# A change to a kernel

A Trainium2 kernel in raw Bass. Each change is traced through the code before it is run; then its result is given, and at the end why.

## The inputs

From the reference program:

~~~python
kernel_name = 'mk_perceiver_d1_seqx_r2_9a9650'
~~~

The reference program's inputs, by name, type and shape:

~~~text
x: float32 [16, 64, 512]
ctx_768: float32 [16, 1601, 384]
L0_xattn_ln1_g: float32 [512]
L0_xattn_ln1_b: float32 [512]
L0_xattn_ln2_g: float32 [384]
L0_xattn_ln2_b: float32 [384]
L0_xattn_Wq: float32 [512, 512]
L0_xattn_bq: float32 [512]
L0_xattn_Wk: float32 [384, 512]
L0_xattn_bk: float32 [512]
L0_xattn_Wv: float32 [384, 512]
L0_xattn_bv: float32 [512]
L0_xattn_Wo: float32 [512, 512]
L0_xattn_bo: float32 [512]
L0_attn_Wq: float32 [512, 512]
L0_attn_bq: float32 [512]
L0_attn_Wk: float32 [512, 512]
L0_attn_bk: float32 [512]
L0_attn_Wv: float32 [512, 512]
L0_attn_bv: float32 [512]
L0_attn_Wo: float32 [512, 512]
L0_attn_bo: float32 [512]
L0_attn_rel_emb: float32 [1023, 32]
L0_ffn_W1: float32 [2048, 512]
L0_ffn_b1: float32 [2048]
L0_ffn_W2: float32 [512, 2048]
L0_ffn_b2: float32 [512]
~~~

## The kernel

This version passes the check below. Parts that the changes do not touch are left out, as marked.

~~~python
from contextlib import ExitStack
import concourse.bass as bass
from concourse import mybir
F32 = mybir.dt.float32
F16 = mybir.dt.float16
BF16 = mybir.dt.bfloat16
ALU = mybir.AluOpType
ACT = mybir.ActivationFunctionType
AX = mybir.AxisListType
P = 128
def build_program(nc, A, out):
    B, L, D = A["x"].shape
    _, S, DC = A["ctx_768"].shape
    E = A["L0_xattn_Wq"].shape[1]
    ROWS = B * L
    NT = ROWS // P
    KD, KC, KE = D // P, DC // P, E // P
    FT = S // P
    TAIL = S - FT * P
    NJ = FT + 1
    NP = B // 2
    CH = 4
    NCH = (NJ + CH - 1) // CH
    NL = (NJ + 1) // 2
# ... lines 25 to 30 stand in the diff
    with ctx:
        def sb(name, shape, dt=F32):
            return ctx.enter_context(nc.sbuf_tensor(name, shape, dt))
        def sem(name):
            return ctx.enter_context(nc.semaphore(name))
        bank = [ctx.enter_context(nc.psum_tensor(f"bank{i}", [P, 512], F32)) for i in range(2)]
        s_ps = ctx.enter_context(nc.psum_tensor("s_ps", [P, 2048], F32))
        scores_ps = [s_ps[:, 0:1024], s_ps[:, 1024:2048]]
        u_ps = ctx.enter_context(nc.psum_tensor("u_ps", [P, 512], F32))
        max_ps = ctx.enter_context(nc.psum_tensor("max_ps", [P, 512], F32))
        ones_f = sb("ones_f", [P, P])
        ident_f = sb("ident_f", [P, P])
# ... lines 43 to 45 left out
        VEC = {}
# ... lines 47 to 52 left out
        NVEC = rows
# ... lines 54 to 61 left out
        t_vec = sb("t_vec", [P, KE])
        u_const = sb("u_const", [P, KC])
        c_const = sb("c_const", [P, 1])
# ... lines 65 to 68 left out
        def carve(at, shape, dt=F32):
            size = 1
            for n in shape[1:]:
                size *= n
            size *= mybir.dt.size(dt)
            assert at % 4 == 0 and at + size <= AREA, (at, size)
            v = area[0:shape[0], at // 4:(at + size + 3) // 4]
            v = v if dt == F32 else v.bitcast(dt)
            if len(shape) > 2:
                letters = "abcde"[:len(shape) - 1]
                v = v.rearrange(f"p ({' '.join(letters)}) -> p {' '.join(letters)}", **{l: n for l, n in zip(letters[1:], shape[2:])})
            return v, at + (size + 3) // 4 * 4
        at = 0
        wq, at = carve(at, [P, KD, E])
        wk, at = carve(at, [P, KC, E])
        wqT, at = carve(at, [P, KE, D])
        wkT, at = carve(at, [P, KE, DC + 1])
        wqk, at = carve(at, [P, KD, DC + 1])
# ... lines 87 to 90 left out
        vec_rows, _ = carve(at, [NVEC, P])
        xwvo, at = carve(at, [P, KC, D])
# ... lines 93 to 96 left out
        abv, _ = carve(at, [P, D])
        xvo_bias, at = carve(at, [P, D])
        F = A["L0_ffn_b1"].shape[0]
        KF = F // P
        H = D // A["L0_attn_rel_emb"].shape[1]
        DH = D // H
        HC = P // DH
        HP = H // 2
        REL = 2 * L
        MAXP = (A["L0_attn_rel_emb"].shape[0] + 1) // 2
# ... lines 107 to 112 stand in the diff
        small, at = carve(at, [P, 80])
        DENSE_BIG = at
# ... lines 115 to 121 left out
        a_sb, at = carve(at, [P, KC, ROWS])
# ... lines 123 to 126 left out
        pb, at = carve(at, [P, NK])
# ... lines 128 to 133 left out
        mx, at = carve(at, [P, NCH])
        mone, at = carve(at, [P, 1])
        mq, at = carve(at, [P, 1])
        ebias, at = carve(at, [P, 1])
        zs, at = carve(at, [P, 3])
        zt, at = carve(at, [P, 1])
        rz, at = carve(at, [P, 2])
        pT = yT_all[:, KC, :].rearrange("p (s k) -> p s k", k=P)
        NSLOT = ROWS // P
        at = 0
        awq, at = carve(at, [P, KD, D])
        awk, at = carve(at, [P, KD, D])
        awv, at = carve(at, [P, KD, D])
        awo, at = carve(at, [P, KD, D])
        cnat, at = carve(at, [P, DC])
        assert at <= DENSE_KEPT
        at = DENSE_BIG
        w1T, at = carve(at, [P, KD, F], F16)
        w2T, at = carve(at, [P, KF, D], F16)
        c2T, at = carve(at, [P, KC, P])
# ... lines 154 to 161 stand in the diff
        early_wraw = [carve(at + i * WPIECE * 4, [P, WPIECE])[0] for i in range(2)]
        ssb, at = carve(at, [P, H, L])
        psb, at = carve(at, [P, H, L])
        ptT, at = carve(at, [P, HP, P])
        ctxT, at = carve(at, [P, KD, P])
        zn, at = carve(at, [P, D])
        zh, at = carve(at, [P, KD, P], F16)
        zl, at = carve(at, [P, KD, P], F16)
        wneg, _ = carve(at, [P, WPIECE], F16)
        wter = [carve(at + (i + 1) * WPIECE * 2, [P, WPIECE], F16)[0] for i in range(3)]
        gf, at = carve(at, [P, KF, P])
        gh, at = carve(at, [P, KF, P], F16)
        gl, at = carve(at, [P, KF, P], F16)
        xb2, at = carve(at, [P, D])
        ot, at = carve(at, [P, D])
        xc, at = carve(at, [P, D])
        zc, at = carve(at, [P, D])
# ... lines 179 to 184 left out
        STAT1, MV1, VE1, RS1, STAT2, MV2, VE2, RS2 = 0, 6, 8, 9, 10, 16, 18, 19
        WSUM, WSCALE, WTHR, WNTHR, BMAX, FS, FINV, BEXP = 56, 28, 30, 32, 39, 40, 41, 42
# ... lines 187 to 192 stand in the diff
                    "wk_loaded xvo_loaded").split()
        names += ("ln_stat ln_aggr ln_var ln_rstd ln_done xT_ready yT_out").split()
        names += ("query_weights_ps query_weights_out crow_ps cq_products cq_sums cq_ready folded_ps a_ready xvo_ps "
# ... lines 196 to 200 left out
        names += ("dense_loaded rows_loaded abv_loaded zeros_done anti_ready small_ps b1_step b1_max_step "
                    "small_step small_done wsum_done wthr_ready neg_done ternary_done turned_w_ps turned_w_taken "
# ... lines 203 to 217 left out
        tb = [s_ps[:, 512 * i:512 * (i + 1)] for i in range(4)]
        xb3 = [bank[0], bank[1], max_ps]
        OUT_S = 3 * KE
        OUT_T = OUT_S + KE
# ... lines 222 to 240 left out
        def at_least(eng, semaphore, value):
            if not (isinstance(value, int) and value <= 0):
                eng.wait_ge(semaphore, value)
# ... lines 244 to 250 left out
        tbank = [bank[0], bank[1], s_ps[:, 1536:2048]]
        def wait_alone(eng, semaphore, value):
            eng.wait_ge(s["ident_ready"], 1)
            eng.wait_ge(semaphore, value)
        out_rows = out.rearrange("b l d -> (b l) d")
        def rows(t):
            return slice(t * P, (t + 1) * P) if isinstance(t, int) else bass.ds(t * P, P)
        def tile(t):
            return x_sb[:, t, :] if isinstance(t, int) else x_sb[:, bass.ds(t, 1), :].squeeze(1)
        def run_dense(eng, step):
# ... lines 261 to 267 stand in the diff
            step(NT + 1, False, False, True)
        block = ctx.enter_context(nc.Block())
        @block.sync
        def _(sp):
            sp.dma_start(wk[:, :, :], A["L0_xattn_Wk"].rearrange("(c p) e -> p c e", p=P)).then_inc(s["wk_loaded"], 16)
            sp.dma_start(wq[:, :, :], A["L0_xattn_Wq"].rearrange("(c p) e -> p c e", p=P)).then_inc(s["wq_loaded"], 16)
            for key, (r, n) in VEC.items():
                sp.dma_start(vec_rows[r:r + n, :], A["L0_" + key].rearrange("(c p) -> c p", p=P)).then_inc(s["vec_loaded"], 16)
            for t in range(NT):
                sp.dma_start(x_sb[:, t, :], A["x"].rearrange("b l d -> (b l) d")[t * P:(t + 1) * P, :]).then_inc(x_loaded[t // (NT // 2)], 16)
            def load_pair(p, k):
                b = p % 2
                for u in range(2):
                    if 2 * k < FT:
                        full = ctx_in[2 * p + u, 0:FT * P, :].rearrange("(p j) d -> p j d", j=FT)
                        sp.dma_start(raw[b][:, u, 2 * k:2 * k + 2, :], full[:, 2 * k:2 * k + 2, :]).then_inc(raw_loaded[b][k], 16)
                    else:
                        sp.dma_start(raw[b][0:TAIL, u, FT, :], ctx_in[2 * p + u, FT * P:S, :]).then_inc(raw_loaded[b][k], 16)
            def load_next(p, k):
                sp.wait_ge(s["tile_weighted"], NJ * (p - 2) + min(2 * k + 2, NJ))
# ... lines 288 to 290 left out
            sp.wait_ge(s["query_weights_ps"], 2 * KE + KD + 4)
            sp.dma_start(xwv, A["L0_xattn_Wv"].rearrange("(c p) e -> p c e", p=P)).then_inc(s["xvo_loaded"], 16)
            sp.dma_start(xwo, A["L0_xattn_Wo"].rearrange("(c p) e -> p c e", p=P)).then_inc(s["xvo_loaded"], 16)
            sp.wait_ge(s["xT_ready"], NT)
            sp.wait_ge(s["cq_sums"], NT)
            for k in range(NL):
                load_pair(1, k)
            def load_for_sum(i):
                if i >= 4:
                    sp.wait_ge(s["wsum_done"], 2 * (i - 3))
                src = w_piece(i)
                sp.dma_start(wsum_raw[:, i % 4, :].rearrange("p (c e) -> p c e", c=src.shape[1]), src).then_inc(wsum_loaded[i % 4], 16)
            sp.wait_ge(s["a_ready"], 2 * KC)
            sp.wait_ge(s["xvo_ps"], XVO_ROW + 1)
# ... lines 305 to 307 left out
            for h in range(HC):
                sp.dma_start(rel_rows[:, h, :], A["L0_attn_rel_emb"][first_rel:first_rel + REL, :]).then_inc(s["rows_loaded"], 16)
            for dst, key in ((xbo, "xattn_bo"), (abo, "attn_bo"), (fb2, "ffn_b2")):
                sp.dma_start(dst, A["L0_" + key].partition_broadcast(P)).then_inc(s["rows_loaded"], 16)
# ... lines 312 to 316 left out
            sp.wait_ge(s["wsum_done"], 2 * NW)
            for dst, key in ((awq, "attn_Wq"), (awk, "attn_Wk"), (awv, "attn_Wv"), (awo, "attn_Wo")):
                sp.dma_start(dst, A["L0_" + key].rearrange("(c p) e -> p c e", p=P)).then_inc(s["dense_loaded"], 16)
            sp.wait_ge(s["pt_taken"], len(PT_USES))
            def load_w(i):
                if i in W_BEFORE:
                    sp.wait_ge(s["ternary_done"], W_BEFORE[i] + 1)
                src = w_piece(i)
                sp.dma_start(wraw[W_BUF[i]].rearrange("p (c e) -> p c e", c=src.shape[1]), src).then_inc(wraw_loaded[W_BUF[i]], 16)
# ... lines 326 to 337 stand in the diff
                for v in range(2):
                    src = bass.AP(tensor=skew.tensor, offset=v * L * H * REL + L - 1, ap=[[H * REL - 1, L], [REL, H], [1, L]])
                    sp.dma_start(rsk[v * L:(v + 1) * L, :, :], src).then_inc(s["skew_loaded"], 16)
            def store(t):
                wait_alone(sp, s["out_ready"], t + 1)
                sp.dma_start(out_rows[rows(t), :], ot).then_inc(s["stored"], 16)
# ... lines 344 to 353 left out
            sp.wait_ge(s["stored"], 16 * NT)
        @block.gpsimd
        def _(pool):
# ... lines 357 to 361 left out
            for i in range(4):
                sl = slice(NT // 2 * (i % 2), NT // 2 * (i % 2 + 1))
                pool.wait_ge(s["ln_var"], i + 1)
                pool.tensor_tensor(ln_r[:, sl], ln_ve[:, sl], minus_half[:, 0:NT // 2], ALU.pow).then_inc(s["ln_rstd"], 1)
# ... lines 366 to 372 left out
            def norm(p, j, u):
                b, i, m = p % 2, stat_at(u, j), P if j < FT else TAIL
                pool.tensor_scalar(raw[b][0:m, u, j, :], raw[b][0:m, u, j, :], negmu[b][0:m, i:i + 1], rs[b][0:m, i:i + 1],
                                   ALU.add, ALU.mult).then_inc(s["key_normed"], 1)
# ... lines 377 to 390 left out
            pool.wait_ge(s["rows_loaded"], 16 * (HC + 3))
            pool.tensor_tensor(xbo, xbo, xvo_bias, ALU.add).then_inc(s["x_biased"], 1)
            pool.wait_ge(s["x_biased"], 1)
            def with_bias(ts):
# ... lines 395 to 402 stand in the diff
                if isinstance(t, int) and t == 0:
                    with_bias(range(1, NT))
                if att:
                    pw(VE2, RS2, t - 1, "ln2_var", "ln2_rstd")
                    pool.wait_ge(s["att_out_taken"], t)
                    at_least(pool, s["out_ready"], t - 1)
                    pool.tensor_tensor(xb2, zc, fb2, ALU.add).then_inc(s["residual2_ready"], 1)
            run_dense(pool, dense)
        @block.scalar
# ... lines 412 to 424 stand in the diff
            act.wait_ge(s["query_weights_ps"], 2 * KE + 2)
            for e in range(KE):
                act.activation(t_vec[:, e:e + 1], u_ps[:, KE + e:KE + e + 1], ACT.Identity, bias=col("xattn_bq", e), scale=1.0).then_inc(s["query_weights_out"], 1)
            for c in range(KD):
                act.wait_ge(s["query_weights_ps"], 2 * KE + 3 + c)
                act.activation(wqk[:, c, :], tb[c][:, 0:DC + 1], ACT.Identity, bias=0.0, scale=col("xattn_ln1_g", c)).then_inc(s["query_weights_out"], 1)
            act.wait_ge(s["query_weights_ps"], 2 * KE + KD + 4)
            act.copy(u_const[:, :], u_ps[:, 8:8 + KC]).then_inc(s["query_weights_out"], 1)
            act.copy(c_const[:, :], u_ps[:, 16:17]).then_inc(s["query_weights_out"], 1)
            def rows_out(h):
                for t in range(NT // 2 * h, NT // 2 * (h + 1)):
                    act.wait_ge(s["xT_ready"], t + 1)
                    act.copy(yT_all[:, :, t * P:(t + 1) * P], xb3[t % 3][:, :].rearrange("p (c r) -> p c r", c=KD)).then_inc(s["yT_out"], 1)
            def xvo_out(i, src):
                act.wait_ge(s["xvo_ps"], i + 1)
                if i == 0:
                    for e in range(KE):
                        act.activation(sv_vec[:, e:e + 1], src[:, e:e + 1], ACT.Identity, bias=col("xattn_bv", e), scale=1.0).then_inc(s["xvo_taken"], 1)
                elif i <= XVO_TURNED:
                    act.copy(wvT[:, i - 1, :], src[:, 0:DC]).then_inc(s["xvo_taken"], 1)
                elif i < XVO_ROW:
                    m = i - XVO_TURNED - 1
                    act.activation(xwvo[:, m, :], src[:, :], ACT.Identity, bias=0.0, scale=col("xattn_ln2_g", m)).then_inc(s["xvo_taken"], 1)
                else:
                    act.copy(xvo_bias, src[:, :]).then_inc(s["xvo_taken"], 1)
            rows_out(0)
            rows_out(1)
            def magnitude(i, half):
                if half == 0:
                    act.wait_ge(wsum_loaded[i % 4], 16 * (i // 4 + 1))
                part = wsum_raw[:, i % 4, half * WPIECE // 2:(half + 1) * WPIECE // 2]
                act.activation(part, part, ACT.Abs, bias=0.0, scale=1.0, accum_out=sm(WSUM + 2 * i + half)).then_inc(s["wsum_done"], 1)
            def evacuate(p, j):
                c, m = NCH * p + j // CH, P if j < FT else TAIL
                if c == 1:
                    act.wait_ge(s["cq_sums"], NT)
                at_least(act, s["chunk_scored"], c - 1)
                for u in range(2):
                    i = 2 * (NJ * p + j) + u
                    act.wait_ge(s["key_turned"], i + 1)
                    act.copy(xT[c % 2][:, u, :, (j % CH) * P:(j % CH) * P + m],
                             tbank[i % 3][:, 0:KC * P].rearrange("p (c k) -> p c k", c=KC)[:, :, 0:m]).then_inc(s["turned_copied"], 1)
            def exps(q, part):
                act.wait_ge(s["exp_bias_ready"], q + 1)
                src, sl = ((s_ps[:, 0:CH * P], slice(0, CH * P)), (max_ps[:, 0:TAIL], slice(FT * P, NK)),
# ... lines 470 to 472 left out
            def pt_out(q, g):
# ... lines 474 to 479 left out
                act.copy(pT[0:m, o:o + n, :], max_ps[0:m, 0:n * P].rearrange("p (s k) -> p s k", k=P)).then_inc(s["pt_taken"], 1)
            def context_out(r):
                act.wait_ge(s["pt_turned"], PT_COUNT[r, NCH] + 1)
                act.copy(cT[:, :, r * P:(r + 1) * P], max_ps[:, 0:KC * P].rearrange("p (c q) -> p c q", c=KC)).then_inc(s["pt_taken"], 1)
# ... lines 484 to 503 left out
            def gelus(t, f4s):
                for f4 in f4s:
                    act.wait_ge(s["hidden_ps"], 4 * t + f4 + 1)
                    if f4 % 2 == 0:
                        at_least(act, s["gelu_low_ready%d" % (f4 // 2)], t)
                    for f in range(4):
                        act.activation(gf[:, 4 * f4 + f, :], FBANK[f4][:, f * P:(f + 1) * P], ACT.Gelu, bias=col("ffn_b1", 4 * f4 + f),
                                       scale=1.0).then_inc(s["gelu_done"], 1)
            def row_exp(t):
                act.wait_ge(s["rowsub_done"], t + 1)
                act.activation(psb, ssb, ACT.Exp, bias=0.0, scale=1.0).then_inc(s["rowexp_done"], 1)
# ... lines 515 to 521 stand in the diff
                at_least(act, s["v_ps"], t)
                act.copy(yT.rearrange("p a b -> p (a b)"), ws[:, :]).then_inc(s["yT_taken"], 1)
            def q_out(t):
                act.wait_ge(s["q_ps"], t + 1)
                for m in range(KD):
# ... lines 527 to 546 stand in the diff
                act.copy(zh.rearrange("p a b -> p (a b)"), ww[:, :]).then_inc(s["z_high_ready"], 1)
            def turned_out(t, place):
                if not isinstance(t, int) or t > 1:
                    return
                for g in TURN_AT[t].get(place, []):
                    act.wait_ge(s["turned_w_ps"], g + 1)
                    i, half = g // 2, g % 2
                    src = u_ps[:, :].bitcast(F16)
                    if i < NW // 2:
                        act.copy(w1T[:, 2 * half:2 * half + 2, 4 * i * P:4 * (i + 1) * P], src.rearrange("p (o f) -> p o f", o=2)).then_inc(s["turned_w_taken"], 1)
                    else:
                        act.copy(w2T[:, 8 * half:8 * half + 8, (i - 4) * P:(i - 3) * P], src.rearrange("p (f o) -> p f o", f=8)).then_inc(s["turned_w_taken"], 1)
            def dense(t, proj, att, ffn):
# ... lines 560 to 570 left out
                    row_exp(t - 1)
                if proj:
                    q_out(t)
# ... lines 574 to 580 stand in the diff
                for place in ("att_turn", "values", "att_values", "att_o"):
                    turned_out(t, place)
            run_dense(act, dense)
# ... lines 584 to 591 stand in the diff
                    ins = pe.transpose(tb[e][:, c * P:(c + 1) * P], wk[:, c, e * P:(e + 1) * P], ident_f[:, :])
                ins.then_inc(s["query_weights_ps"], 1)
            pe.wait_ge(s["wq_loaded"], 16)
            for e in range(KE):
                pe.wait_ge(s["query_weights_out"], e + 1)
# ... lines 597 to 602 stand in the diff
                    for c in range(kk):
                        ins = pe.matmul(u_ps[:, KE * n + e:KE * n + e + 1], w[:, c, e * P:(e + 1) * P], col(vec_key, c),
                                        start=(c == 0), stop=(c == kk - 1))
                ins.then_inc(s["query_weights_ps"], 1)
            pe.wait_ge(s["query_weights_out"], OUT_S)
            for c in range(KD):
# ... lines 609 to 622 stand in the diff
                    at_least(pe, s["yT_out"], t - 2)
# ... lines 624 to 629 stand in the diff
                    ins = pe.matmul(tb[3][:, c * P:(c + 1) * P], wqk[:, c, DC:DC + 1].to_broadcast([P, P]), ident_f[:, :], start=True, stop=True)
                ins.then_inc(s["crow_ps"], 1)
            def fold(h, m, dst):
                if m == 0:
                    pe.wait_ge(s["yT_out"], NT // 2 * (h + 1))
                    pe.wait_ge(s["query_weights_out"], OUT_C)
                for c in range(KD):
                    ins = pe.matmul(dst[:, :], wqk[:, c, m * P:(m + 1) * P], yT_all[:, c, h * 512:(h + 1) * 512], start=(c == 0), stop=(c == KD - 1))
                ins.then_inc(s["folded_ps"], 1)
# ... lines 639 to 656 left out
            def extra(j):
                kind, i = EXTRA[j]
                dst = (u_ps, max_ps)[j % 2]
                if kind == "fold":
                    if i >= 2:
                        pe.wait_ge(s["a_ready"], KC + i - 1)
                    fold(1, i, dst)
                else:
                    if i < 2:
                        pe.wait_ge(s["a_ready"], KC + i + 2)
# ... lines 667 to 677 stand in the diff
                    pe.wait_ge(s["yT_out"], NT)
                for u in range(2):
                    i = 2 * (NJ * p + j) + u
                    if i == 2:
                        pe.wait_ge(s["cq_sums"], NT)
# ... lines 683 to 686 left out
                    at_least(pe, s["turned_copied"], i - 2)
# ... lines 688 to 690 left out
            def scores(p, ch):
                x = xT[(NCH * p + ch) % 2]
                n = CH * P if ch < NCH - 1 else TAIL
                if ch == 0 and p in (0, NP // 2):
                    pe.wait_ge(s["a_ready"], KC * (1 + p // (NP // 2)))
# ... lines 696 to 759 left out
            def small_sums():
                pe.wait_ge(s["anti_ready"], 1)
                pe.wait_ge(s["rows_loaded"], 16 * (HC + 3))
                pe.matmul(wr[:, 0:REL], rel_rows.rearrange("r h d -> r (h d)"), anti_f[:, :], start=True, stop=True).then_inc(s["small_ps"], 1)
                pe.wait_ge(s["wsum_done"], 2 * NW)
                pe.matmul(ww[:, 0:2 * NW], ones_f[:, :], sm(WSUM, 2 * NW), start=True, stop=True).then_inc(s["small_ps"], 1)
                pe.wait_ge(s["b1_step"], 1)
                pe.transpose(gbank[0][0:1, 0:P], sm(BMAX), ident_f[:, :]).then_inc(s["small_ps"], 1)
                pe.wait_ge(s["b1_step"], 2)
                pe.matmul(gbank[1][:, 0:2], ones_f[0:1, :], small[0:1, 44:46], start=True, stop=True).then_inc(s["small_ps"], 1)
            def turn_w(t, place):
                if not isinstance(t, int) or t > 1:
                    return
                for g in TURN_AT[t].get(place, []):
                    i, half = g // 2, g % 2
                    pe.wait_ge(s["ternary_done"], i + 1)
                    at_least(pe, s["turned_w_taken"], g)
                    for b in range(8):
                        at = (b % 4) * D + (2 * half + b // 4) * P if i < NW // 2 else (8 * half + b) * P
                        ins = pe.transpose(u_ps[:, b * P // 2:(b + 1) * P // 2].bitcast(F16), wter[i % 3][:, at:at + P], ident_h[:, :])
                    ins.then_inc(s["turned_w_ps"], 1)
            def xattn_o(t):
                pe.wait_ge(s["context_tile_ready"], t + 1)
                at_least(pe, s["att_out_taken"], t - 1)
                for c in range(KC):
# ... lines 785 to 797 stand in the diff
                    if f4 == 0:
                        pe.wait_ge(s["z_low_ready"], t + 1)
# ... lines 800 to 807 left out
            def att_turn(t):
                pe.wait_ge(s["probs_ready"], t + 1)
                for i in range(2):
                    for q in range(4):
                        hp = 4 * i + q
# ... lines 813 to 819 left out
            def ffn_out(t, quarters):
                half = quarters[0] // 2
                pe.wait_ge(s["gelu_low_ready%d" % half], t + 1)
                if quarters[0] == 0:
                    at_least(pe, s["out_ready"], t)
                for f in range(KF // 4 * quarters[0], KF // 4 * (quarters[-1] + 1)):
                    for g in (gh, gl):
                        ins = pe.matmul(u_ps[:, :], g[:, f, :], w2T[:, f, :], start=(f == 0 and g is gh), stop=(f == KF - 1 and g is gl))
                if quarters[-1] == 3:
# ... lines 829 to 841 stand in the diff
                    pe.wait_ge(s["gelu_done"], KF * (t - 2) + (12 if w is awq else 16))
                for m in range(KD):
                    for c in range(KD):
# ... lines 845 to 865 stand in the diff
                for c in range(KD):
                    ins = pe.transpose(ww[:, c * P:(c + 1) * P], zn[:, c * P:(c + 1) * P], ident_f[:, :])
                ins.then_inc(s["z_turned"], 1)
            def dense(t, proj, att, ffn):
# ... lines 870 to 887 left out
                if ffn:
                    ffn_in(t - 2, [3])
# ... lines 890 to 896 stand in the diff
                    turn_w(t, "k")
                if ffn:
# ... lines 899 to 901 left out
                if proj:
                    relative(t)
# ... lines 904 to 910 stand in the diff
                    values(t)
                turn_w(t, "values")
# ... lines 913 to 924 left out
        def _(dve):
            def stats(w):
# ... lines 927 to 938 left out
                if j % 2 or j == NJ - 1:
# ... lines 940 to 942 left out
                    dve.tensor_scalar(ve[b][:, sl], mv[b][:, sl, 1], EPS, None, ALU.add).then_inc(s["var_ready"], 1)
                    dve.tensor_scalar(negmu[b][:, sl], mv[b][:, sl, 0], -1.0, None, ALU.mult).then_inc(s["negmu_ready"], 1)
            dve.wait_ge(s["vec_turned"], 1)
            dve.tensor_copy(vec[:, :], max_ps[:, 0:NVEC]).then_inc(s["vec_ready"], 1)
            dve.tensor_scalar(vec_s[:, :], max_ps[:, 0:NVEC], SCALE, None, ALU.mult).then_inc(s["vec_ready"], 1)
            for u in range(2):
                dve.memset(mv[u][:, :, :], 1.0).then_inc(s["padding_set"], 1)
            def row_stats(i, h):
                src = (x_sb, y)[i]
                half = range(NT // 2 * h, NT // 2 * (h + 1))
# ... lines 953 to 963 left out
            def row_norm(i, h):
                src = (x_sb, y)[i]
# ... lines 966 to 983 left out
            def query_constants():
                dve.wait_ge(s["crow_ps"], 1)
                dve.wait_ge(s["ln_done"], 2 * NT)
                for t in range(NT):
                    at_least(dve, s["cq_sums"], t)
                    dve.tensor_tensor_reduce(yw, y[:, t, :], tb[3][:, :], 1.0, 0.0, ALU.mult, ALU.add, cq[:, t:t + 1]).then_inc(s["cq_sums"], 1)
                dve.wait_ge(s["cq_sums"], NT)
                dve.wait_ge(s["query_weights_out"], OUT_C)
                dve.tensor_scalar(cq[:, :], cq[:, :], c_const[:, :], SCALE, ALU.add, ALU.mult).then_inc(s["cq_ready"], 1)
# ... lines 993 to 1017 left out
            def context(r):
# ... lines 1019 to 1021 left out
                dve.tensor_scalar(cnat, u_ps[:, 0:DC], rz[:, r % 2:r % 2 + 1], None, ALU.mult).then_inc(s["context_scaled"], 1)
# ... lines 1023 to 1046 left out
            def link(ins):
                chain[0] += 1
                ins.then_inc(s["small_step"], 1)
                dve.wait_ge(s["small_step"], chain[0])
            def small_values():
                dve.wait_ge(s["small_ps"], 3)
                dve.tensor_reduce(small[0:1, 44:45], gbank[0][0:1, 0:P], AX.X, ALU.max).then_inc(s["b1_max_step"], 1)
                dve.tensor_reduce(small[0:1, 45:46], gbank[0][0:1, 0:P], AX.X, ALU.max).then_inc(s["b1_max_step"], 1)
                dve.wait_ge(s["b1_max_step"], 2)
                dve.tensor_scalar(ksc[:, :], vec[:, VEC["attn_bk"][0]:VEC["attn_bk"][0] + KD], DH ** -0.5, None, ALU.mult).then_inc(s["b1_step"], 1)
                for w in range(2):
                    link(dve.tensor_reduce(sm(WSCALE + w), ww[:, NW * w:NW * (w + 1)], AX.X, ALU.add))
                link(dve.tensor_scalar(sm(WTHR, 2), sm(WSCALE, 2), 1.0 / (F * D), 1e-8, ALU.mult, ALU.max))
# ... lines 1060 to 1062 left out
                dve.wait_ge(s["small_ps"], 4)
                INT = mybir.dt.int32
                link(dve.tensor_scalar(sm(BEXP), gbank[1][:, 0:1], float(D), None, ALU.add))
# ... lines 1066 to 1075 stand in the diff
                at_least(dve, s["ternary_done"], i)
                dve.tensor_scalar(wneg, wraw[W_BUF[i]], sm(WNTHR + i // 4), None, ALU.is_lt).then_inc(s["neg_done"], 1)
                dve.wait_ge(s["neg_done"], i + 1)
                at_least(dve, s["turned_w_ps"], 2 * (i - 2))
# ... lines 1080 to 1082 left out
            dve.tensor_reduce(sm(BMAX), vec[:, VEC["ffn_b1"][0]:VEC["ffn_b1"][0] + KF], AX.X, ALU.max, apply_absolute_value=True).then_inc(s["b1_step"], 1)
            def context_tile(t):
                at_least(dve, s["xattn_ps"], t)
                src = cT[:, :, t * P:(t + 1) * P] if isinstance(t, int) else cT[:, :, bass.ds(t * P, P)]
                dve.tensor_copy(c2T, src).then_inc(s["context_tile_ready"], 1)
            def layer_norm(t, src, dst, stat, mvc, vec_, rsc, names):
                a, b, c_, d_, e_ = names
                dve.bn_stats(sm(stat, 6), src).then_inc(s[a], 1)
# ... lines 1091 to 1093 left out
                dve.tensor_scalar(sm(vec_), sm(mvc + 1), EPS, None, ALU.add).then_inc(s[c_], 1)
                dve.wait_ge(s[d_], t + 1)
                dve.tensor_scalar(dst, src, sm(mvc), sm(rsc), ALU.subtract, ALU.mult).then_inc(s[e_], 1)
# ... lines 1097 to 1103 stand in the diff
                dve.wait_ge(s["radd_done"], t + 1)
                dve.tensor_reduce(rows16[:, 0, :], ssb, AX.X, ALU.max).then_inc(s["rowmax_done"], 1)
                dve.wait_ge(s["rowmax_done"], t + 1)
                dve.tensor_tensor(ssb, ssb, rows16[:, 0, :].unsqueeze(2).to_broadcast([P, H, L]), ALU.subtract).then_inc(s["rowsub_done"], 1)
            def softmax_b(t):
                dve.wait_ge(s["rowexp_done"], t + 1)
                dve.tensor_reduce(rows16[:, 1, :], psb, AX.X, ALU.add).then_inc(s["rowsum_done"], 1)
# ... lines 1111 to 1119 left out
                dve.tensor_tensor(psb, psb, rows16[:, 4, :].unsqueeze(2).to_broadcast([P, H, L]), ALU.mult).then_inc(s["probs_ready"], 1)
            def x1(t):
                dve.wait_ge(s["x_biased"], t + 2)
                dve.wait_ge(s["xattn_ps"], t + 1)
                dve.tensor_tensor(xc, tile(t), ws[:, :], ALU.add).then_inc(s["xattn_taken"], 1)
                dve.wait_ge(s["xattn_taken"], t + 1)
                dve.tensor_tensor(tile(t), xc, abo, ALU.add).then_inc(s["residual_ready"], 1)
                layer_norm(t, xc, yn, STAT1, MV1, VE1, RS1, ("ln1_stats", "ln1_moments", "ln1_var", "ln1_rstd", "y_ready"))
            def x2(t):
# ... lines 1129 to 1131 left out
                dve.tensor_tensor(zc, tile(t), ws[:, :], ALU.add).then_inc(s["att_out_taken"], 1)
                dve.wait_ge(s["att_out_taken"], t + 1)
                layer_norm(t, zc, zn, STAT2, MV2, VE2, RS2, ("ln2_stats", "ln2_moments", "ln2_var", "ln2_rstd", "z_ready"))
            def gelu_parts(t, half):
                sl = slice(KF // 2 * half, KF // 2 * (half + 1))
                dve.wait_ge(s["gelu_done"], KF * t + KF // 2 * (half + 1))
                if half == 0:
                    at_least(dve, s["ffn_out_ps"], t)
                dve.tensor_scalar(gh[:, sl, :], gf[:, sl, :], sm(FS), None, ALU.mult).then_inc(s["gelu_high_ready"], 1)
                dve.wait_ge(s["gelu_high_ready"], 2 * t + half + 1)
# ... lines 1142 to 1162 stand in the diff
            def result(t):
                dve.wait_ge(s["ffn_out_ps"], t + 1)
                dve.wait_ge(s["residual2_ready"], t + 1)
                at_least(dve, s["stored"], 16 * t)
                dve.scalar_tensor_tensor(out=ot, in0=u_ps[:, :], scalar=sm(FINV), in1=xb2, op0=ALU.mult, op1=ALU.add).then_inc(s["out_ready"], 1)
            def dense(t, proj, att, ffn):
# ... lines 1169 to 1188 left out
                if first == 1:
                    ternary(6)
# ... lines 1191 to 1198 stand in the diff
                    ternary(2)
                    ternary(3)
# ... lines 1201 to 1222 left out
~~~

## The check

Each version is built for the chip and then run in the instruction-level simulator with its race detector on. The run must end, and the outputs must be finite and agree with the reference within bounds. A version can fail by a data race, a semaphore race, a deadlock, NaN or inf, wrong values, a read of memory that it has not written, or a refusal by the build. The simulator fills memory that was never written with NaN and refuses most reads of bytes that still belong to an earlier tile.

## Change 1, to the kernel above

~~~diff
--- before.py
+++ after.py
@@ -25,6 +25,7 @@
     LEAD = 4
     NB = (NJ + 1) // 2
     NK = FT * P + TAIL
+    WARM = 20
     SCALE = float(E) ** -0.5
     EPS = 1e-5
     ctx = ExitStack()
@@ -107,6 +108,7 @@
         rows16, _ = carve(at, [P, 5, H])
         rel_rows, at = carve(at, [REL, HC, DH])
         relbd, at = carve(at, [P, HC, REL])
+        relT = relbd[:, 0, :]
         xbo, at = carve(at, [P, D])
         abo, at = carve(at, [P, D])
         fb2, at = carve(at, [P, D])
@@ -154,8 +156,8 @@
         yn, at = carve(at, [P, D])
         yT, at = carve(at, [P, KD, P])
         q2T, at = carve(at, [P, KD, P])
-        kbd, at = carve(at, [P, KD, 2, HC, L])
-        vbd, at = carve(at, [P, HP, 2, 2, DH])
+        k2T, at = carve(at, [P, KD, P])
+        v2, at = carve(at, [P, 2, D // 2])
         anti_f, _ = carve(at, [P, P])
         gs, at = carve(at, [P, H, REL])
         rsk, at = carve(at, [P, H, L])
@@ -187,6 +189,7 @@
         ksc = sm(48, KD)
         skew = nc.dram_tensor("skew", (P, H * REL), F32, kind="Internal").ap()
         ws, wr, ww = bank[0], bank[1], max_ps
+        hbank = [s_ps[:, 512 * i:512 * (i + 1)] for i in range(HC)]
         gbank = [scores_ps[1][:, 0:512], scores_ps[1][:, 512:1024]]
         names = []
         names += ("consts_ready ident_ready padding_set vec_loaded vec_turned vec_ready wq_loaded "
@@ -261,7 +264,7 @@
             step(0, True, False, False)
             step(1, True, True, False)
             step(2, True, True, True)
-            with eng.Fori(3, NT - 1) as t:
+            for t in range(3, NT - 1):
                 step(t, True, True, True)
             step(NT - 1, True, True, True)
             step(NT, False, True, True)
@@ -326,12 +329,15 @@
             for i in range(4):
                 load_w(i)
             sp.wait_ge(s["x_biased"], 1)
-            sp.dma_start(abv, A["L0_attn_bv"].partition_broadcast(P)).then_inc(s["abv_loaded"], 16)
+            for o in range(2):
+                half = A["L0_attn_bv"].rearrange("(c o n) -> o c n", o=2, n=P)[o]
+                sp.dma_start(abv[o * L:(o + 1) * L, 0:D // 2].rearrange("p (c n) -> p c n", n=P),
+                             half.partition_broadcast(L)).then_inc(s["abv_loaded"], 16)
             for i in range(4, 6):
                 load_w(i)
             def skew_store(t):
                 at_least(sp, s["radd_done"], t)
-                sp.wait_ge(s["relative_taken"], KD * (t + 1))
+                sp.wait_ge(s["relative_taken"], HC * (t + 1))
                 sp.dma_start(skew, gs.rearrange("p h r -> p (h r)")).then_inc(s["skew_stored"], 16)
             def skew_load(t):
                 sp.wait_ge(s["skew_stored"], 16 * (t + 1))
@@ -395,8 +401,6 @@
                 for t in ts:
                     pool.tensor_tensor(x_sb[:, t, :], x_sb[:, t, :], xbo, ALU.add).then_inc(s["x_biased"], 1)
             with_bias([0])
-            pool.memset(kbd, 0.0).then_inc(s["zeros_done"], 1)
-            pool.memset(vbd, 0.0).then_inc(s["zeros_done"], 1)
             def dense(t, proj, att, ffn):
                 if proj:
                     pw(VE1, RS1, t, "ln1_var", "ln1_rstd")
@@ -412,13 +416,13 @@
         def _(act):
             act.wait_ge(s["ident_ready"], 1)
             act.copy(ident_h[:, :], ident_f[:, :]).then_inc(s["ident_ready"], 1)
-            act.wait_ge(s["vec_ready"], 2)
             for e in range(KE):
                 act.wait_ge(s["query_weights_ps"], e + 1)
                 act.copy(wkT[:, e, 0:DC], tb[e][:, 0:DC]).then_inc(s["query_weights_out"], 1)
             for e in range(KE):
                 act.wait_ge(s["query_weights_ps"], KE + e + 1)
                 act.copy(wqT[:, e, :], tb[e]).then_inc(s["query_weights_out"], 1)
+            act.wait_ge(s["vec_ready"], 2)
             act.wait_ge(s["query_weights_ps"], 2 * KE + 2)
             for e in range(KE):
                 act.activation(wkT[:, e, DC:DC + 1], u_ps[:, e:e + 1], ACT.Identity, bias=col("xattn_bk", e), scale=1.0).then_inc(s["query_weights_out"], 1)
@@ -515,7 +519,7 @@
             def pt_out(t):
                 for i in range(2):
                     act.wait_ge(s["probs_turned"], 2 * t + i + 1)
-                    at_least(act, s["values_ps"], 2 * t)
+                    at_least(act, s["values_ps"], t)
                     act.copy(ptT[:, 4 * i:4 * i + 4, :].rearrange("p a b -> p (a b)"), gbank[i]).then_inc(s["probs_taken"], 1)
             def yT_out(t):
                 act.wait_ge(s["y_turned"], t + 1)
@@ -527,20 +531,16 @@
                     act.activation(q2T[:, m, :], wr[:, m * P:(m + 1) * P], ACT.Identity, bias=col("attn_bq", m), scale=1.0).then_inc(s["q_taken"], 1)
             def k_out(t):
                 if isinstance(t, int) and t == 0:
-                    act.wait_ge(s["zeros_done"], 2)
                     act.wait_ge(s["small_done"], 1)
                 act.wait_ge(s["k_ps"], t + 1)
                 for m in range(KD):
-                    for h in range(HC):
-                        act.activation(kbd[h * DH:(h + 1) * DH, m, :, h, :],
-                                       ww[h * DH:(h + 1) * DH, m * P:(m + 1) * P].rearrange("p (b j) -> p b j", b=2), ACT.Identity,
-                                       bias=ksc[h * DH:(h + 1) * DH, m:m + 1], scale=DH ** -0.5).then_inc(s["k_taken"], 1)
-            def g_out(t, cs):
-                for c in cs:
-                    act.wait_ge(s["relative_ps"], KD * t + c + 1)
-                    if c == cs[0]:
-                        at_least(act, s["skew_stored"], 16 * t)
-                    act.copy(gs[:, HC * c:HC * (c + 1), :].rearrange("p a b -> p (a b)"), gbank[c % 2]).then_inc(s["relative_taken"], 1)
+                    act.activation(k2T[:, m, :], ww[:, m * P:(m + 1) * P], ACT.Identity, bias=ksc[:, m:m + 1],
+                                   scale=DH ** -0.5).then_inc(s["k_taken"], 1)
+            def g_out(t):
+                act.wait_ge(s["relative_ps"], t + 1)
+                at_least(act, s["skew_stored"], 16 * t)
+                for h in (2, 3, 0, 1):
+                    act.copy(gs[:, KD * h:KD * (h + 1), :].rearrange("p a b -> p (a b)"), hbank[h]).then_inc(s["relative_taken"], 1)
             def z_out(t):
                 act.wait_ge(s["z_turned"], t + 1)
                 at_least(act, s["hidden_ps"], 4 * t)
@@ -574,7 +574,7 @@
                     turned_out(t, "q")
                     k_out(t)
                     turned_out(t, "k")
-                    g_out(t, range(KD))
+                    g_out(t)
                 turned_out(t, "relative")
                 if att:
                     pt_out(t - 1)
@@ -584,8 +584,8 @@
         @block.tensor
         def _(pe):
             pe.wait_ge(s["ident_ready"], 2)
-            pe.wait_ge(s["vec_loaded"], 16 * len(VEC))
-            pe.transpose(max_ps[:, 0:NVEC], vec_rows[:, :], ident_f[0:NVEC, 0:NVEC]).then_inc(s["vec_turned"], 1)
+            for i in range(WARM):
+                pe.transpose(u_ps[:, i % 4 * P:(i % 4 + 1) * P], ident_f[:, :], ident_f[:, :])
             pe.wait_ge(s["wk_loaded"], 16)
             for e in range(KE):
                 for c in range(KC):
@@ -597,6 +597,8 @@
                 for c in range(KD):
                     ins = pe.transpose(tb[e][:, c * P:(c + 1) * P], wq[:, c, e * P:(e + 1) * P], ident_f[:, :])
                 ins.then_inc(s["query_weights_ps"], 1)
+            pe.wait_ge(s["vec_loaded"], 16 * len(VEC))
+            pe.transpose(max_ps[:, 0:NVEC], vec_rows[:, :], ident_f[0:NVEC, 0:NVEC]).then_inc(s["vec_turned"], 1)
             pe.wait_ge(s["vec_ready"], 2)
             for n, (w, vec_key, kk) in enumerate(((wk, "xattn_ln2_b", KC), (wq, "xattn_ln1_b", KD))):
                 for e in range(KE):
@@ -609,14 +611,6 @@
                 for e in range(KE):
                     ins = pe.matmul(tb[c][:, 0:DC + 1], wqT[:, e, c * P:(c + 1) * P], wkT[:, e, :], start=(e == 0), stop=(e == KE - 1))
                 ins.then_inc(s["query_weights_ps"], 1)
-            pe.wait_ge(s["query_weights_out"], OUT_T)
-            for m in range(KC):
-                for e in range(KE):
-                    ins = pe.matmul(u_ps[:, 8 + m:9 + m], wkT[:, e, m * P:(m + 1) * P], t_vec[:, e:e + 1], start=(e == 0), stop=(e == KE - 1))
-            ins.then_inc(s["query_weights_ps"], 1)
-            for e in range(KE):
-                ins = pe.matmul(u_ps[:, 16:17], t_vec[:, e:e + 1].to_broadcast([P, P]), wkT[:, e, DC:DC + 1], start=(e == 0), stop=(e == KE - 1))
-            ins.then_inc(s["query_weights_ps"], 1)
             def turn_rows(h):
                 for t in range(NT // 2 * h, NT // 2 * (h + 1)):
                     pe.wait_ge(s["ln_done"], NT + t + 1)
@@ -624,6 +618,15 @@
                     for c in range(KD):
                         ins = pe.transpose(xb3[t % 3][:, c * P:(c + 1) * P], y[:, t, c * P:(c + 1) * P], ident_f[:, :])
                     ins.then_inc(s["xT_ready"], 1)
+            def query_constants():
+                pe.wait_ge(s["query_weights_out"], OUT_T)
+                for m in range(KC):
+                    for e in range(KE):
+                        ins = pe.matmul(u_ps[:, 8 + m:9 + m], wkT[:, e, m * P:(m + 1) * P], t_vec[:, e:e + 1], start=(e == 0), stop=(e == KE - 1))
+                ins.then_inc(s["query_weights_ps"], 1)
+                for e in range(KE):
+                    ins = pe.matmul(u_ps[:, 16:17], t_vec[:, e:e + 1].to_broadcast([P, P]), wkT[:, e, DC:DC + 1], start=(e == 0), stop=(e == KE - 1))
+                ins.then_inc(s["query_weights_ps"], 1)
             def const_row():
                 pe.wait_ge(s["query_weights_out"], OUT_T + KD)
                 for c in range(KD):
@@ -667,11 +670,13 @@
                     else:
                         pe.wait_ge(s["xvo_taken"], WO_OUT + i - 2)
                     xvo(i, dst)
+            turn_rows(0)
+            query_constants()
             const_row()
-            turn_rows(0)
-            for m in range(KC):
-                fold(0, m, tb[m])
+            fold(0, 0, tb[0])
+            fold(0, 1, tb[1])
             turn_rows(1)
+            fold(0, 2, tb[2])
             def turn(p, j):
                 b, m, g = p % 2, P if j < FT else TAIL, j // 2
                 if p == 0 and j == 0:
@@ -785,13 +790,15 @@
                     ins = pe.matmul(ws[:, :], c2T[:, c, :], xwvo[:, c, :], start=(c == 0), stop=(c == KC - 1))
                 ins.then_inc(s["xattn_ps"], 1)
             def att_scores(t):
-                pe.wait_ge(s["k_taken"], KD * HC * (t + 1))
+                pe.wait_ge(s["k_taken"], KD * (t + 1))
                 pe.wait_ge(s["q_taken"], KD * (t + 1))
-                at_least(pe, s["values_taken"], 4 * t)
+                at_least(pe, s["values_taken"], t)
+                at_least(pe, s["probs_taken"], 2 * t)
                 for c in range(KD):
                     for v in range(2):
-                        ins = pe.matmul(scores_ps[0][v * L:(v + 1) * L, c * HC * L:(c + 1) * HC * L], q2T[:, c, v * L:(v + 1) * L],
-                                        kbd[:, c, v, :, :].rearrange("p h j -> p (h j)"), start=True, stop=True)
+                        for h in range(HC):
+                            ins = pe.matmul(hbank[h][v * L:(v + 1) * L, c * L:(c + 1) * L], q2T[h * DH:(h + 1) * DH, c, v * L:(v + 1) * L],
+                                            k2T[h * DH:(h + 1) * DH, c, v * L:(v + 1) * L], start=True, stop=True)
                 ins.then_inc(s["att_scores_ps"], 1)
             def ffn_in(t, f4s):
                 for f4 in f4s:
@@ -829,13 +836,15 @@
                     ins.then_inc(s["ffn_out_ps"], 1)
             def att_values(t):
                 pe.wait_ge(s["probs_taken"], 2 * (t + 1))
-                pe.wait_ge(s["v_taken"], 4 * (t + 1))
-                for i in range(2):
-                    for q in range(4):
-                        hp = 4 * i + q
-                        ins = pe.matmul(scores_ps[0][:, hp * P:(hp + 1) * P], vbd[:, hp, :, :, :].rearrange("p a b c -> p (a b c)"), ptT[:, hp, :],
-                                        start=True, stop=True)
-                    ins.then_inc(s["values_ps"], 1)
+                pe.wait_ge(s["v_taken"], t + 1)
+                for c2 in range(KD // 2):
+                    for v in range(2):
+                        for h in range(HC):
+                            for o in range(2):
+                                ins = pe.matmul(hbank[o][h * DH:(h + 1) * DH, c2 * P + v * L:c2 * P + (v + 1) * L],
+                                                v2[o * L:(o + 1) * L, v, c2 * P + h * DH:c2 * P + (h + 1) * DH],
+                                                ptT[o * L:(o + 1) * L, 2 * h + c2, v * L:(v + 1) * L], start=True, stop=True)
+                ins.then_inc(s["values_ps"], 1)
             def q_or_k(t, dst, w, done, ffn):
                 pe.wait_ge(s["yT_taken"], t + 1)
                 if ffn:
@@ -845,21 +854,27 @@
                         ins = pe.matmul(dst[:, m * P:(m + 1) * P], w[:, c, m * P:(m + 1) * P], yT[:, c, :], start=(c == 0), stop=(c == KD - 1))
                 ins.then_inc(s[done], 1)
             def att_o(t):
-                pe.wait_ge(s["values_taken"], 4 * (t + 1))
+                pe.wait_ge(s["values_taken"], t + 1)
                 for c in range(KD):
                     ins = pe.matmul(ws[:, :], ctxT[:, c, :], awo[:, c, :], start=(c == 0), stop=(c == KD - 1))
                 ins.then_inc(s["att_out_ps"], 1)
             def relative(t):
                 pe.wait_ge(s["q_taken"], KD * (t + 1))
+                at_least(pe, s["clip_done"], t)
                 at_least(pe, s["probs_taken"], 2 * (t - 1))
                 for c in range(KD):
-                    if c >= 2:
-                        pe.wait_ge(s["relative_taken"], KD * t + c - 1)
-                    pe.matmul(gbank[c % 2], q2T[:, c, :], relbd.rearrange("p h r -> p (h r)"), start=True, stop=True).then_inc(s["relative_ps"], 1)
+                    for h in range(HC):
+                        ins = pe.matmul(hbank[h][:, c * REL:(c + 1) * REL], q2T[h * DH:(h + 1) * DH, c, :], relT[h * DH:(h + 1) * DH, :],
+                                        start=True, stop=True)
+                ins.then_inc(s["relative_ps"], 1)
             def values(t):
                 pe.wait_ge(s["q_taken"], KD * (t + 1))
-                for c in range(KD):
-                    ins = pe.matmul(wr[:, :], yT[:, c, :], awv[:, c, :], start=(c == 0), stop=(c == KD - 1))
+                for v in range(2):
+                    for c in range(KD):
+                        w = awv[:, c, :].rearrange("p (c o n) -> p o c n", o=2, n=P)
+                        for o in range(2):
+                            ins = pe.matmul(wr[o * L:(o + 1) * L, v * (D // 2):(v + 1) * (D // 2)], yT[:, c, v * L:(v + 1) * L], w[:, o, :, :],
+                                            start=(c == 0), stop=(c == KD - 1))
                 ins.then_inc(s["v_ps"], 1)
             def z_turn(t):
                 pe.wait_ge(s["z_ready"], t + 1)
@@ -890,7 +905,7 @@
                 if proj:
                     if isinstance(t, int) and t == 0:
                         pe.wait_ge(s["small_done"], 1)
-                    at_least(pe, s["v_taken"], 4 * t)
+                    at_least(pe, s["v_taken"], t)
                     q_or_k(t, wr, awq, "q_ps", ffn)
                     turn_w(t, "q")
                     q_or_k(t, ww, awk, "k_ps", ffn)
@@ -904,7 +919,7 @@
                 turn_w(t, "relative")
                 if att:
                     if proj:
-                        pe.wait_ge(s["relative_taken"], KD * (t + 1))
+                        pe.wait_ge(s["relative_taken"], HC * t + 2)
                     att_turn(t - 1)
                 turn_w(t, "att_turn")
                 if proj and ffn:
@@ -1066,10 +1081,7 @@
                 link(dve.tensor_scalar(sm(BEXP).bitcast(INT), sm(BEXP).bitcast(INT), 0x7F800000, None, ALU.bitwise_and))
                 link(dve.tensor_scalar(sm(FS).bitcast(INT), sm(BEXP).bitcast(INT), -1.0, float((127 + 14 + 127) << 23), ALU.mult, ALU.add))
                 link(dve.tensor_scalar(sm(FINV).bitcast(INT), sm(BEXP).bitcast(INT), 1.0, float(-(14 << 23)), ALU.mult, ALU.add))
-                link(dve.memset(relbd, 0.0))
-                for h in range(HC - 1):
-                    link(dve.tensor_copy(relbd[h * DH:(h + 1) * DH, h, :], wr[h * DH:(h + 1) * DH, 0:REL]))
-                dve.tensor_copy(relbd[(HC - 1) * DH:, HC - 1, :], wr[(HC - 1) * DH:, 0:REL]).then_inc(s["small_done"], 1)
+                dve.tensor_copy(relT, wr[:, 0:REL]).then_inc(s["small_done"], 1)
             def ternary(i):
                 dve.wait_ge(s["wthr_ready"], 2)
                 dve.wait_ge(wraw_loaded[W_BUF[i]], 16 * (W_BUF[:i + 1].count(W_BUF[i])))
@@ -1097,7 +1109,7 @@
             def softmax_a(t):
                 dve.wait_ge(s["att_scores_ps"], t + 1)
                 at_least(dve, s["rowexp_done"], t)
-                dve.tensor_scalar(ssb.rearrange("p a b -> p (a b)"), scores_ps[0][:, :], 1e5, -1e5, ALU.min, ALU.max).then_inc(s["clip_done"], 1)
+                dve.tensor_scalar(ssb.rearrange("p (h c) b -> p h (c b)", h=HC), s_ps[:, :].rearrange("p (h n) -> p h n", h=HC)[:, :, 0:KD * L], 1e5, -1e5, ALU.min, ALU.max).then_inc(s["clip_done"], 1)
                 dve.wait_ge(s["clip_done"], t + 1)
                 dve.wait_ge(s["skew_loaded"], 32 * (t + 1))
                 dve.tensor_tensor(ssb, ssb, rsk, ALU.add).then_inc(s["radd_done"], 1)
@@ -1142,21 +1154,13 @@
                 dve.scalar_tensor_tensor(out=gl[:, sl, :], in0=gf[:, sl, :], scalar=sm(FS), in1=gh[:, sl, :], op0=ALU.mult,
                                          op1=ALU.subtract).then_inc(s["gelu_low_ready%d" % half], 1)
             def ctx_out(t):
-                dve.wait_ge(s["values_ps"], 2 * (t + 1))
-                pv = scores_ps[0][:, :].rearrange("p (hc two r) -> p two hc r", two=2, r=P)
-                for v in range(2):
-                    for b2 in range(2):
-                        dve.tensor_copy(ctxT[v * L:(v + 1) * L, :, b2 * L:(b2 + 1) * L],
-                                        pv[b2 * L:(b2 + 1) * L, v, :, b2 * L:(b2 + 1) * L]).then_inc(s["values_taken"], 1)
+                dve.wait_ge(s["values_ps"], t + 1)
+                dve.tensor_copy(ctxT.rearrange("p (c o) r -> p o c r", o=2),
+                                s_ps[:, 0:1024].rearrange("p (o x) -> p o x", o=2)[:, :, 0:2 * P].rearrange("p o (c r) -> p o c r", r=P)).then_inc(s["values_taken"], 1)
             def v_out(t):
                 dve.wait_ge(s["v_ps"], t + 1)
-                src = wr[:, :].rearrange("p (hp v d) -> p hp v d", v=2, d=DH)
-                bias = abv.rearrange("p (hp v d) -> p hp v d", v=2, d=DH)
-                for v in range(2):
-                    for b2 in range(2):
-                        r = slice(b2 * L, (b2 + 1) * L)
-                        dve.tensor_tensor(vbd[v * L:(v + 1) * L, :, b2, v, :], src[r, :, v, :], bias[r, :, v, :],
-                                          ALU.add).then_inc(s["v_taken"], 1)
+                dve.tensor_tensor(v2, wr[:, :].rearrange("p (v x) -> p v x", v=2), abv[:, 0:D // 2].unsqueeze(1).to_broadcast([P, 2, D // 2]),
+                                  ALU.add).then_inc(s["v_taken"], 1)
             def z_low(t):
                 dve.wait_ge(s["z_high_ready"], t + 1)
                 dve.tensor_tensor(zl.rearrange("p a b -> p (a b)"), ww[:, :], zh.rearrange("p a b -> p (a b)"), ALU.subtract).then_inc(s["z_low_ready"], 1)
@@ -1191,8 +1195,7 @@
                 if att:
                     ctx_out(t - 1)
                 if first == 0:
-                    dve.wait_ge(s["zeros_done"], 2)
-                    dve.wait_ge(s["abv_loaded"], 16)
+                    dve.wait_ge(s["abv_loaded"], 32)
                 if proj:
                     v_out(t)
                 if first == 0:
~~~

### Trace

1. Hunks, in order.
- `WARM = 20`: a constant.
- `relT = relbd[:, 0, :]`: a view of `relbd`.
- `k2T`, `v2` replace `kbd`, `vbd`: SBUF areas that shrink.
- `hbank`: four 512-column views of `s_ps`.
- `run_dense`: `eng.Fori` becomes a Python `for`.
- sync: `abv` arrives in two DMAs (`abv_loaded` 32); `relative_taken` is counted by `HC`.
- gpsimd: the memsets and `zeros_done` go.
- scalar: the `vec_ready` wait moves down; `pt_out`, `k_out`, `g_out` are recounted.
- tensor prologue: 20 warm-up transposes into `u_ps`; the `vec_rows` transpose moves after `wq`.
- tensor: the t_vec matmuls become `query_constants`, called after `turn_rows(0)`; `const_row` and the folds are reordered.
- tensor dense: `att_scores`, `att_values`, `relative`, `values` and their waits use row and column tiles.
- vector: `relT` copy, clip layout, `ctx_out`, `v_out`, the `abv_loaded` wait.

2. Sizes. `fold` reads `yT_all[:, c, h * 512:(h + 1) * 512]` after `yT_out >= NT // 2 * (h + 1)`, so one half is 512 rows: NT // 2 = 4 and NT = 8. `xb3` banks are copied as `c r` with c = KD into a 512-column bank, so KD = 4 and D = 512. The skew pattern over two `v` halves gives L = 64 and REL = 128. `relT[h * DH:...]` with HC = P // DH uses the DH = 32 that `HC` = 4 banks imply.

3. Warm-up. Each transpose reads `ident_f` and writes 128 columns of `u_ps`, after `ident_ready` 2. No engine reads these values. The next user of `u_ps` is the bias matmul on the same engine, and the Trainium skill says matmuls complete in program order. The warm-up closes.

4. Moved `vec_rows` transpose. Could ACT and PE now wait on each other here? PE waits `query_weights_out >= e + 1` before the `wq` work; ACT gives those counts by copying `tb[e]`, and its `vec_ready` wait now comes after both copy loops. So PE reaches `vec_turned`, the vector engine copies `max_ps` and gives `vec_ready` 2, and PE and ACT both pass. Closed; the two moves belong together.

5. `query_weights_ps` counts. The `wk` turns give KE, the `wq` turns KE, the two bias groups 2, the wqk products KD. That is 2KE + KD + 2. The last two increments, to 2KE + KD + 4, come only from the body of `query_constants`.

6. The new call order on PE:
`turn_rows(0)`
`query_constants()`
`const_row()`
Formerly the two increments came before any `turn_rows`. Inside `turn_rows(0)` t runs 0, 1, 2, 3, with waits `ln_done >= NT + t + 1` and `at_least(pe, s["yT_out"], t - 2)`.
- t = 0: value -2, no wait; writes `bank[0]`.
- t = 1: value -1, no wait; writes `bank[1]`.
- t = 2: value 0, no wait; writes `max_ps`.
- t = 3: value 1, a real wait: `xb3[0]` is reused, so `yT_out` must reach 1.

7. Who raises `yT_out`? ACT's `rows_out`: `act.copy(yT_all[...], xb3[t % 3]...).then_inc(s["yT_out"], 1)`. In the ACT stream the first call, `rows_out(0)`, follows
`act.wait_ge(s["query_weights_ps"], 2 * KE + KD + 4)`
and the copies of `u_const` and `c_const`. The diff leaves that order alone. Could ACT pass with fewer counts? By step 5 PE has given 2KE + KD + 2 when it enters `turn_rows(0)`, two short. ACT stops at this wait, `yT_out` stays 0, PE stops at t = 3, and the two missing increments lie behind that stop on PE's own queue.

8. Can anything else break the cycle? `query_weights_ps` has no printed increment on another engine, and `yT_out` appears as an increment in `rows_out` only. The dense function named `yT_out` raises `yT_taken`, far later. The sync queue also waits for 2KE + KD + 4 before loading `xwv`, so it joins the wait. `at_least` drops a wait only for values of 0 or less, and 1 is not. The cycle holds on every schedule, with no timing involved.

9. Remaining places, briefly. `att_scores` gives each row tile h its own bank `hbank[h]`, so the row-tile warning of the Trainium skill's PSUM page (different row tiles must not write one bank at once) is respected; `relative` does likewise, and `att_values` separates o by `hbank[o]`. Operands sit at partitions 32h and 64o, legal tile starts.

10. `values`: `start=(c == 0)` for o = 0 and 1 with both groups open. They write partitions 0-63 and 64-127, different quadrants, and `first_mm` clears bits only in the quadrants written. The v = 1 group opens after the v = 0 group ends and nothing more is accumulated there. This closes.

11. `att_turn(t - 1)` after `relative_taken >= HC * t + 2`: `g_out` copies `(2, 3, 0, 1)`, and `gbank` is banks 2 and 3, so the first two copies free exactly these. `abv` is written at rows 0-63 and 64-127 for 256 columns, and `v_out` reads `abv[:, 0:D // 2]` after 32. Removing `zeros_done` removes its three waits as well. Parts of the dense order are left out, but they lie after the stop.

12. Weighing. The only fault found is the cycle of steps 6 to 8: PE at t = 3 of `turn_rows(0)` needs ACT's first row copy, and ACT needs PE's `query_constants` first. It lies in the prologue and is certain, ahead of anything in the rewritten attention. The forecast is a deadlock.

Verdict before the run: it deadlocks (chance of passing: 3 in 100).

### Result

The version deadlocked.

~~~text
DeadlockException: Deadlock detected!
simulate(): machine quiescent with 53 timeline(s) still parked — deadlock:
  core 0 I-2153: parked on SemWait { wait: SyncWait { sync_type: semaphore, id: 115, ant_name: Some("yT_out"), wait_mode: sem_ge_imm, wait_value: Some(1), wait_reg: None }, receive_overhead_ns: 29 }
  core 0 I-374: parked on SemWait { wait: SyncWait { sync_type: semaphore, id: 129, ant_name: Some("var_ready"), wait_mode: sem_ge_imm, wait_value: Some(3), wait_reg: None }, receive_overhead_ns: 35 }
  core 0 I-7053: parked on SemWait { wait: SyncWait { sync_type: semaphore, id: 118, ant_name: Some("crow_ps"), wait_mode: sem_ge_imm, wait_value: Some(1), wait_reg: None }, receive_overhead_ns: 11 }
[cut]
~~~

## Trying a fix

Steps 6 to 8 found it: I-2153, parked on yT_out at 1, is PE at t = 3 of turn_rows(0); I-7053, on crow_ps at 1, is the vector engine behind it. The message is cut. ACT must run rows_out(0) before its 2 * KE + KD + 4 wait, matching PE's new order.

~~~diff
--- before.py
+++ after.py
@@ -433,7 +433,4 @@
                 act.wait_ge(s["query_weights_ps"], 2 * KE + 3 + c)
                 act.activation(wqk[:, c, :], tb[c][:, 0:DC + 1], ACT.Identity, bias=0.0, scale=col("xattn_ln1_g", c)).then_inc(s["query_weights_out"], 1)
-            act.wait_ge(s["query_weights_ps"], 2 * KE + KD + 4)
-            act.copy(u_const[:, :], u_ps[:, 8:8 + KC]).then_inc(s["query_weights_out"], 1)
-            act.copy(c_const[:, :], u_ps[:, 16:17]).then_inc(s["query_weights_out"], 1)
             def rows_out(h):
                 for t in range(NT // 2 * h, NT // 2 * (h + 1)):
@@ -453,4 +450,7 @@
                     act.copy(xvo_bias, src[:, :]).then_inc(s["xvo_taken"], 1)
             rows_out(0)
+            act.wait_ge(s["query_weights_ps"], 2 * KE + KD + 4)
+            act.copy(u_const[:, :], u_ps[:, 8:8 + KC]).then_inc(s["query_weights_out"], 1)
+            act.copy(c_const[:, :], u_ps[:, 16:17]).then_inc(s["query_weights_out"], 1)
             rows_out(1)
             def magnitude(i, half):
~~~

ACT answers turn_rows(0), PE gives its last two query_weights_ps counts, and ACT's constant copies precede the first fold and rows_out(1). No total changes. yT_all is now written before PE's last wkT reads, a race if left-out carves overlap them. The rewritten attention has not run: att_scores(0) has no printed wait for g_out(0)'s reads of hbank. Both risks lower the odds, but the cycle itself is gone. Chance of passing: 72 in 100.

The patched version passed the check.

The patched version, not run on a chip, passed with its one move on ACT, which cures the cycle and keeps PE's new order. It gives up only the early place of the copies to `u_const` and `c_const`, now behind the first row copies. Neither risk in the forecast raised a report. Both rested on left-out lines, and the run does not show which of those order `g_out(0)` before `att_scores(0)`.

## Why change 1 failed

The deciding rule comes from the code: two in-order streams deadlock when each waits for an increment that lies behind the other's wait. In the kernel before the change PE gave its last two `query_weights_ps` counts before any `turn_rows`, and that protected ACT's order. The `var_ready` wait is likely a further consequence. A chip, not run, would hang too.

The trace in hindsight. The forecast was right. Steps 5 to 8 decided it, and they hold.

Step 11 is false where it says "Removing `zeros_done` removes its three waits as well". The diff removes two waits, `act.wait_ge(s["zeros_done"], 2)` and `dve.wait_ge(s["zeros_done"], 2)`, and two increments from the memsets.

Step 2 turns a copy round: `rows_out` copies out of the 512-column bank into `yT_all`, not into the bank; its sizes stand. Step 2 takes DH = 32 from `HC` rather than from a printed shape; the cycle does not need it, only NT // 2 = 4. The patched version leaves the rewritten attention as it was and passes, so the simulator reports no fault in the code that steps 9 to 11 treat.

To carry over. When a block that raises a semaphore is moved later on one engine's queue, check each consumer's in-order stream for increments placed behind its wait on that semaphore which the producer now needs first.
